# A change to a kernel

A Trainium2 kernel in raw Bass. Each change is traced through the code before it is run; then its result is given, and at the end why.

## The inputs

The reference program's inputs, by name, type and shape:

~~~text
L0_attn_x: float32 [4, 512, 512]
L0_attn_qkv: float32 [512, 1536]
L0_attn_o_proj: float32 [512, 512]
L0_attn_gamma: float32 [512]
L0_attn_beta: float32 [512]
L0_ffn_W1: float32 [2048, 512]
L0_ffn_W2: float32 [512, 2048]
L0_ffn_W3: float32 [2048, 512]
L1_attn_B: float32 [256, 512]
L1_attn_C: float32 [512, 256]
L1_attn_D: float32 [512]
L1_ffn_gate_w: float32 [1408, 512]
L1_ffn_up_w: float32 [1408, 512]
L1_ffn_down_w: float32 [512, 1408]
L1_ffn_gate_s: float32 [1408]
L1_ffn_up_s: float32 [1408]
L1_ffn_down_s: float32 [512]
~~~

## The kernel

This version passes the check below. Parts that the changes do not touch are left out, as marked.

~~~python
from contextlib import ExitStack
import numpy as np
import concourse.bass as bass
import concourse.mybir as mybir
from concourse.alu_op_type import AluOpType as ALU
F32 = mybir.dt.float32
F32R = mybir.dt.float32r
I32 = mybir.dt.int32
MAX = bass.bass_isa.ReduceOp.max
ACT = mybir.ActivationFunctionType
AX = mybir.AxisListType
P = 128
D = 512
KD = D // P
CH = 4
TOK = 512
# ... lines 17 to 19 left out
HB = 1408
# ... lines 21 to 25 left out
UNITS = {"A": HA // P, "B": HB // P}
BLOCKS = {"A": HA // P, "B": HB // P, "S": HS // P}
GROUPS = {"A": [(2 * g, 2 * g + 1) for g in range(HA // P // 2)],
          "B": [(0, 1, 2)] + [(2 * g + 1, 2 * g + 2) for g in range(1, HB // P // 2)],
          "S": [(0, 1)]}
W13_BASE = {"A": 0, "B": UNITS["A"], "S": UNITS["A"] + UNITS["B"]}
W2_BASE = {"A": 0, "B": BLOCKS["A"], "S": BLOCKS["A"] + BLOCKS["B"]}
PASSES = [("A", 0, 0), ("A", 0, 1), ("A", 2, 0), ("A", 2, 1), ("B", 3, 0), ("B", 3, 1), ("B", 5, 0), ("B", 5, 1)]
BEFORE_T, BEFORE_B, BEFORE_S = 2, 4, 6
W_OF = {"p1": 1, "p5": 3, "p6": 4, "p2": 2, "p7": 5, "p3": 6, "p4": 0}
FIRST_W, LATER_W, LAST_W = slice(2 * 128, 10 * 128), slice(10 * 128, 14 * 128), slice(0, 2 * 128)
X_OF = {"p1": 0, "p5": 1, "p6": 2, "p2": 3, "p7": 4, "p3": 5, "p4": 6}
BX, BY, BZ, BW, BV, RING = 0, 1, 2, 3, 4, 5
WARMING = 11
FW_PARTS = [(0, slice(i, i + 1)) for i in range(4)] + [(1, slice(0, 2)), (1, slice(2, 4)), (2, slice(0, 4)), (3, slice(0, 4))]
MIX_IN = (3, 4, 10, 12)
TWICE_IN, TURNED_EARLY = (12, 13, 14, 15), (13, 14, 15)
# ... lines 43 to 58 stand in the diff
        self.u0, self.v0, self.n, self.w2_0 = u0, v0, UNITS[kind], w2_0
        self.groups = GROUPS[kind]
        self.offset = 2 if no == 0 else 0
        self.open = (1, 2, self.n - 1) if kind == "B" else ()
        self.norms = NORMS.get(no, tuple(range(self.offset + 3, self.offset + 3 + PT // 2)))
        self.turn_slots = TURNS.get(no, tuple(range(self.offset + 4, self.offset + 4 + PT // 2)))
        self.downs = [[] for _ in range(self.n + 1)]
        self.turns = [[] for _ in range(self.n + 1)]
class Plan:
    def __init__(self):
# ... lines 69 to 74 stand in the diff
                self.turn += PT
                self.downs_before_t = self.d
                self.user = {}
            if no == BEFORE_S:
                self.state_space()
            self.add_pass(no)
    def use(self, key, banks):
        self.bank[key] = b = RING + 3 - banks + self.uses % banks
        self.free_by[key] = self.user.get(b)
        self.user[b] = key
        self.uses += 1
    def add_pass(self, no):
        kind, li, pair = PASSES[no]
        ps = Pass(no, kind, li, pair, self.u, self.u + (no >= BEFORE_S), self.w2)
        self.passes.append(ps)
        tiles = {s: [] for s in range(ps.n + 1)}
        split, newest = len(ps.groups) - 2 if kind == "B" else -1, {}
        for g, blocks in enumerate(ps.groups):
            for i in range(PT):
                if g != split or i < TT:
                    tiles[min(ps.n, blocks[-1] + 1 + i // TT)].append((g, i))
        for s in range(ps.n + 1):
            for g, i in tiles[s]:
                self.before[self.d] = newest.get(i)
                newest[i] = self.d
                if s == ps.n and kind == "B" and i < len(END_BANKS):
                    self.bank["d", self.d] = END_BANKS[i]
                    self.user[END_BANKS[i]] = ("d", self.d)
                    ps.downs[s].append((g, i, self.d))
                    self.d += 1
                else:
                    self.down(ps.downs[s], g, i, 3)
# ... lines 107 to 109 left out
            if no == BEFORE_T - 1:
                if s in TURNED_EARLY:
                    for j, b in enumerate((BV, BX)):
                        n = 2 * TURNED_EARLY.index(s) + j
                        self.bank["t", n] = b
                        ps.turns[s].append((n, n))
            elif no < len(PASSES) - 1 and s in ps.turn_slots:
                for j in range(2):
                    self.use(("n", self.turn), 3)
                    ps.turns[s].append((self.turn, 2 * ps.turn_slots.index(s) + j))
                    self.turn += 1
        if kind == "B":
# ... lines 122 to 128 stand in the diff
        for g, blocks in enumerate(ps.groups):
            for j, b in enumerate(blocks):
                for c in (0, 1):
                    self.hid_set[self.u + b, c] = (5 + c if j == 2 else j if c == 0 else 3 if j else 2 + 2 * (g % 2))
        self.u += ps.n
        self.w2 += BLOCKS[kind]
    def down(self, tiles, g, i, banks):
        self.use(("d", self.d), banks)
        tiles.append((g, i, self.d))
        self.d += 1
    def state_space(self):
# ... lines 140 to 146 left out
        for what, c, tiles in STATE_ORDER:
            for i in tiles:
                if what == "down":
                    self.down(self.s_downs[c], 0, TT * c + i, 4)
                elif what == "turn":
                    self.use(("s", TT * (c - 2) + i), 4)
                elif what == "next":
# ... lines 154 to 163 left out
def build(nc, t):
    plan = Plan()
# ... lines 166 to 171 left out
    with ExitStack() as ctx:
# ... lines 173 to 177 left out
        for region, size in (("x", 32 * KIB), ("xc", 56 * KIB), ("xs", 20 * KIB), ("w13", 28 * KIB), ("w2", 16 * KIB),
                             ("hid", 20 * KIB), ("sg", 6 * KIB), ("xn", 8 * KIB), ("sp", 16 * KIB), ("hds", 2 * KIB),
# ... lines 180 to 187 left out
        xs = at("xs", [P, 5, 2, TOK], F32, "xs")
# ... lines 189 to 191 left out
        hid_more = [at(f"hid_more{i}", [P, 2, TOK], F32R, "xs", (4 + 8 * i) * KIB) for i in range(2)]
        sg = at("sg", [P, 3, TOK], F32, "sg")
# ... lines 194 to 199 left out
        skip_row = at("skip_row", [P, D], F32, "xs", 16 * KIB)
        prep13 = at("prep13", [P, 2, 14 * P], F32R, "xs")
        prep2 = at("prep2", [P, 2, D], F32R, "xs", 14 * KIB)
# ... lines 203 to 211 left out
        xt_hi = [at(f"xt_hi{i}", [P, KD, TOK], F32R, r) for i, r in enumerate(("xs", "sp"))]
        xt_lo = [at(f"xt_lo{i}", [P, KD, TOK], F32R, r, 8 * KIB) for i, r in enumerate(("xs", "sp"))]
# ... lines 214 to 222 left out
        stage = [at(f"stage{j}", [P, D], F32, *((("sg", 0), ("sg", 2 * KIB), ("hid", 16 * KIB), ("hid", 18 * KIB))[j]))
# ... lines 224 to 242 left out
        up_s = small[:, 2 * KD + HB // P:]
# ... lines 244 to 262 left out
        assert misc[0] <= top
# ... lines 264 to 295 left out
        y_seeded, z_seeded, w_seeded, p5_kept, c22_ready = (sem("y_seeded"), sem("z_seeded"), sem("w_seeded"),
                                                            sem("p5_kept"), sem("c22_ready"))
        c11_read, c12_read, c21_read, c22_read = sem("c11_read"), sem("c12_read"), sem("c21_read"), sem("c22_read")
# ... lines 299 to 304 left out
        turn_ready, turned, sums_ready = sem("turn_ready"), sem("turned"), sem("sums_ready")
        xc_hi_ready, xc_ready = sem("xc_hi_ready"), sem("xc_ready")
# ... lines 307 to 319 left out
        T_UNITS = passes[BEFORE_T].u0
        T_DOWNS = plan.downs_before_t
        S_UNIT, S_W2 = plan.s_unit, plan.s_w2
        t_use = {("x", 1, 1): 0, ("q", 0, 0): 1, ("q", 0, 1): 2}
        for c in range(CH):
            extra = {0: [("x", 2, 0), ("q", 1, 0), ("x", 2, 1), ("q", 1, 1)],
                     1: [("x", 3, 0), ("q", 2, 0), ("x", 3, 1), ("q", 2, 1)],
                     2: [("s", 0, 0), ("q", 3, 0), ("s", 0, 1), ("q", 3, 1), ("s", 1, 0), ("s", 1, 1)], 3: []}[c]
            for key in [("v", c, 0), ("v", c, 1)] + extra:
# ... lines 329 to 334 left out
        for ps in passes[BEFORE_B:]:
            for s in range(2, ps.n):
                landed[(ps.v0 + s) % 2] += 1
                last_nth[ps.no, s] = landed[(ps.v0 + s) % 2]
# ... lines 339 to 342 left out
        def converted(no, m):
            return conv_base(no) + CONVERSIONS[no].index(m) + 1
        def turns_before(no):
            return PT * (no + 1 + (no >= BEFORE_S))
        def hid_of(u, c):
            h = plan.hid_set[u, c]
            return hid[:, h, :, :] if h < 5 else hid_more[h - 5][:, :, :]
        def seeds_before(ps):
            return PT * (ps.no - BEFORE_B)
        def ended_before(ps, i):
            return passes[ps.no - 1].downs[-1][i][2] + 1
        def after_ternary(ps, s):
# ... lines 355 to 364 stand in the diff
        def bank_tiles(b):
            return bank(b).rearrange("p (h k t) -> p h k t", h=2, k=2)
        def odd(n):
            return n < W13_BASE["B"] and n % 2 == 1
        def raw(n, r):
            return 8 + (r - 1) % 4 if odd(n) else r
        def raw_landed(n):
            if odd(n):
                return flat_in[1], 48 * (n // 2 + 1)
# ... lines 374 to 377 left out
        def w13_place(kind, s, name):
            return (W_OF[name] + 4) % 7 if kind == "A" and s % 2 else W_OF[name]
# ... lines 380 to 389 left out
        sources = [xs[:, 0, :, :], xn[:, 0:2, :], xs[:, 4, :, :], xs[:, 2, :, :], xs[:, 1, :, :], xs[:, 3, :, :],
                   xn[:, 2:4, :]]
        freeing = [p1_done, p5_done, p6_done, p2_done, p7_done, p3_done, p4_done]
        s_sources = [xs[:, 0, :, :], xs[:, 2, :, :], xs[:, 1, :, :], xs[:, 3, :, :]]
# ... lines 394 to 414 left out
        def stage_of(s, j):
            if s == 1:
                return xs[:, 4 - j // 2, j % 2, :]
            return stage[j][:, :] if s < 3 else x[:, 3 * TT + j, :]
        @block.sync
        def _(sp):
            def w13_part(v, block, cols, landed):
                sp.dma_start(w13[:, v % 2, 0, cols].bitcast(F32), w13_kept[block][:, cols]).then_inc(landed[v % 2], 16)
            def w13_load(v, block, second_before=None, with_low=True):
                if v < 2 * UNITS["A"]:
# ... lines 425 to 442 left out
            def w13_low_load(v, block):
                n = v - passes[1].v0
# ... lines 445 to 448 left out
            def w2_load(n, block):
# ... lines 450 to 453 left out
                if n < 2 * BLOCKS["A"]:
# ... lines 455 to 474 left out
            def w13_out(n):
# ... lines 476 to 478 left out
                elif W13_BASE["B"] <= n < W13_BASE["S"]:
# ... lines 480 to 563 left out
            for s in range(1, UNITS["A"]):
                if s + 1 < UNITS["A"]:
# ... lines 566 to 573 left out
            w13_load(passes[1].v0, 0)
            for ps in passes[1:]:
# ... lines 576 to 583 left out
                for s in range(ps.n):
                    early = ps.kind == "B" and s < 4
                    if s + 1 < ps.n:
                        w13_load(ps.v0 + s + 1, W13_BASE[ps.kind] + s + 1,
                                 ps.u0 + s - 1 if ps.kind == "B" and s else None, not early)
                    else:
                        w2_load(ps.w2_0 + s, W2_BASE[ps.kind] + s)
                        if ps.no + 1 < len(passes):
                            following = passes[ps.no + 1]
                            if following.no == BEFORE_S:
                                w13_load(S_UNIT, W13_BASE["S"])
                                for b in range(BLOCKS["S"]):
                                    w2_load(S_W2 + b, W2_BASE["S"] + b)
                            w13_load(following.v0, W13_BASE[following.kind])
                    if s + 1 < ps.n:
                        w2_load(ps.w2_0 + s, W2_BASE[ps.kind] + s)
                    if early:
                        w13_low_load(ps.v0 + s + 1, W13_BASE[ps.kind] + s + 1)
# ... lines 602 to 609 left out
                    if ps.no == BEFORE_S - 1 and s == 1:
                        sp.wait_ge(xc_ready, conv_base(ps.no) + 7)
# ... lines 612 to 624 left out
        def _(pe):
# ... lines 626 to 664 left out
            def bank_free(kind, n):
                user = plan.free_by[kind, n]
                if user:
                    pe.wait_ge(freed[user[0]], user[1] + 1)
            def product(ps, s, name, b, start, exact, done):
                v, w = ps.v0 + s, w13_place(ps.kind, s, name)
                if s == 0:
                    pe.wait_ge(xc_ready, converted(ps.no, X_OF[name]))
                for k in range(2):
                    ws = slice((2 * w + k) * P, (2 * w + k + 1) * P)
                    last = three(pe, bank(b), w13[:, v % 2, 0, ws], w13[:, v % 2, 1, ws], xc_hi[:, X_OF[name], k, :],
                                 xc_lo[:, X_OF[name], k, :], start and k == 0, k == 1, "a" if exact else None, not start)
                last.then_inc(done, 1)
# ... lines 678 to 685 stand in the diff
                    pe.wait_ge(w13_in[v % 2], nth(v - passes[1].v0, 2))
                    if ps.kind == "A":
# ... lines 688 to 693 stand in the diff
                    pe.wait_ge(t_free, len(t_use))
                if ps.no == BEFORE_S and s == 0:
                    pe.wait_ge(tanh_ready, 2 * CH)
                if after_ternary(ps, s):
                    pe.wait_ge(added, ended_before(ps, END_BANKS.index(BX)))
                if u:
                    pe.wait_ge(c11_read, u)
# ... lines 701 to 710 stand in the diff
                    pe.wait_ge(fw_out, 13)
                if ps.no == BEFORE_T and s == 0:
                    pe.wait_ge(att_added, TT * (CH - 1) + 1)
                if ps.no == BEFORE_S and s == 0:
                    user, n = plan.state_user[BV]
                    pe.wait_ge(freed[user], n + 1)
# ... lines 717 to 725 stand in the diff
                    rest_wait(ps, s)
                    if s > 1:
# ... lines 728 to 735 stand in the diff
            def group(ps, g, i, b, start, stop, exact, waits=False):
                blocks, c, ts = ps.groups[g], i // TT, slice(i % TT * P, (i % TT + 1) * P)
                for j, block in enumerate(blocks):
                    if waits:
                        pe.wait_ge(hid_ready, plan.lo_no[ps.u0 + block, c])
                    n, h = ps.w2_0 + block, hid_of(ps.u0 + block, c)
                    last = three(pe, bank(b), h[:, 0, ts], h[:, 1, ts], w2[:, n % 4, 0, :], w2[:, n % 4, 1, :],
                                 start and j == 0, stop and j == len(blocks) - 1, "b" if exact else None, not start)
                return last
            def group_wait(ps, g):
                for b in ps.groups[g]:
# ... lines 747 to 749 left out
                    else:
                        pe.wait_ge(w2_in[n % 4], nth(n - BLOCKS["A"], 4))
            def down(ps, g, i, d, exact):
                onto = ps.kind == "B" and g == len(ps.groups) - 1
# ... lines 754 to 759 left out
                group(ps, g, i, plan.bank["d", d], not onto, True, exact, i % TT == 0).then_inc(down_ready, 1)
            def fill(ps, tiles, exact):
                g = len(ps.groups) - 2
                group_wait(ps, g)
                for i in tiles:
                    pe.wait_ge(seeded, seeds_before(ps) + SEED_ORDER.index(i) + 1)
                    last = group(ps, g, i, plan.bank["d", ps.downs[-1][i][2]], False, False, exact,
# ... lines 767 to 769 left out
            def turn_tiles(ps, s):
                for n, tile in ps.turns[s]:
                    if ps.no == BEFORE_T - 1:
                        pe.wait_ge(p5_kept if plan.bank["t", n] == BV else c11_read, ps.u0 + s + 1)
# ... lines 774 to 779 left out
            def run(ps, exact=False):
                early = ps.no == BEFORE_T - 1
                for s in range(ps.n):
                    first_half(ps, s, exact)
                    if s == ps.n - 1:
                        if ps.kind == "B":
                            fill(ps, FILL_ORDER[:1], exact)
                        second_half(ps, s, exact)
# ... lines 788 to 792 left out
                    for k, (g, i, d) in enumerate(ps.downs[s]):
                        down(ps, g, i, d, exact)
                        if early and k == 0 and s < ps.n - 1:
                            turn_tiles(ps, s)
                    if s < ps.n - 1:
                        if not early:
                            turn_tiles(ps, s)
                        second_half(ps, s, exact)
                if ps.kind == "B":
                    fill(ps, FILL_ORDER[1:], exact)
                for g, i, d in ps.downs[ps.n]:
                    down(ps, g, i, d, exact)
            def state_up(c, j):
                b, v, m = 2 * (c % 2) + j, S_UNIT, s_blocks(c).start
                if c < 2:
                    pe.wait_ge(xc_ready, conv_base(BEFORE_S) - 4 + 2 * c + 2)
                    if j == 0:
                        pe.wait_ge(c11_read, S_UNIT)
                        pe.wait_ge(c22_ready, S_UNIT)
                        pe.wait_ge(w_seeded, S_UNIT)
                        pe.wait_ge(c12_read, S_UNIT)
                        pe.wait_ge(c21_read, S_UNIT)
# ... lines 815 to 818 left out
                if c == 0 and j == 0:
                    pe.wait_ge(w13_in[v % 2], nth(v - passes[1].v0, 2))
                    pe.wait_ge(w13_rest_in[v % 2], nth(v - passes[1].v0, 2))
                    pe.wait_ge(w13_lo_in[v % 2], nth(v - passes[1].v0, 2))
# ... lines 823 to 832 left out
            def state_down(c, i, d):
                ts = slice(i * P, (i + 1) * P)
                bank_free("d", d)
                if i == 0:
                    pe.wait_ge(hid_ready, plan.lo_no["s", c, 1])
                    for b in range(BLOCKS["S"]):
                        pe.wait_ge(w2_in[(S_W2 + b) % 4], nth(S_W2 + b - BLOCKS["A"], 4))
# ... lines 840 to 844 left out
            def state_space():
                pe.wait_ge(p5_kept, S_UNIT)
                n = plan.s_turn
                for what, c, tiles in STATE_ORDER:
# ... lines 849 to 852 left out
                    for i in tiles:
# ... lines 854 to 857 left out
                        elif what == "down":
                            state_down(c, i, plan.s_downs[c][i][2])
                        elif what == "next":
# ... lines 861 to 893 left out
            def p_transpose(c, i):
                pe.wait_ge(exp_ready, TT * c + i + 1)
                for k in range(i + 1):
                    last = pe.transpose(ps_[:, 4 + i, k * P:(k + 1) * P], sg[:, i % 2, k * P:(k + 1) * P], ident[:, :])
# ... lines 898 to 918 left out
            def attention():
# ... lines 920 to 930 left out
                for c in range(CH):
# ... lines 932 to 952 left out
                    elif c == 2:
# ... lines 954 to 959 left out
                    elif c == 2:
# ... lines 961 to 977 left out
            def ternary(exact):
                run(passes[4], exact)
                run(passes[5], exact)
                state_space()
                run(passes[6], exact)
                run(passes[7], exact)
# ... lines 984 to 1009 left out
        def _(act):
# ... lines 1011 to 1017 left out
            def fw_scale(s, j):
# ... lines 1019 to 1021 left out
                copy(stage_of(s, j), bank((BX if s < 3 else BV) + j), AF.Copy, scale=0.5 * HA ** -0.5).then_inc(fw_out, 1)
# ... lines 1023 to 1036 left out
            def normalise(event, tile, out):
                i = event % CH * TT + tile
                act.wait_ge(rstd_ready, event + 1)
                return copy(out, x[:, i, :], AF.Identity, bias=shift[:, i:i + 1], scale=rstd[:, i:i + 1])
# ... lines 1041 to 1046 left out
            def convert(ps, m):
                if ps.no == BEFORE_S and m in (0, 3):
                    act.wait_ge(turned, turns_before(ps.no) - TT)
                elif m in (0, 3, 4, 5):
                    act.wait_ge(turned, turns_before(ps.no))
                if m and (ps.no, m) != (BEFORE_S, 3):
                    act.wait_ge(sums_ready, 4 * ps.no + {1: 3, 2: 2, 3: 2, 4: 2, 5: 2, 6: 4}[m])
                if ps.no == 0:
                    act.wait_ge(mix_stored[0], 16)
                    act.wait_ge(fw_full, 12)
                    act.wait_ge(att_lo_done, 2 * KD + 1)
                elif ps.no == BEFORE_T:
                    act.wait_ge(*attention_frees(m))
                elif ps.no == BEFORE_S:
                    if m == 3:
                        act.wait_ge(state_done, 4)
                    else:
                        act.wait_ge(p4_done, S_UNIT + 1)
                else:
                    act.wait_ge(freeing[m], ps.v0 if m == 6 else ps.u0)
                copy(xc_hi[:, m, :, :], sources[m], AF.Copy).then_inc(xc_hi_ready, 1)
            def state_convert(m):
                act.wait_ge(turned, turns_before(BEFORE_S) - PT)
                act.wait_ge(freeing[m], S_UNIT)
                copy(xc_hi[:, m, :, :], s_sources[m], AF.Copy).then_inc(xc_hi_ready, 1)
            def w13_split(n):
# ... lines 1073 to 1080 left out
                else:
                    if n == W13_BASE["B"]:
                        act.wait_ge(xc_ready, 14)
# ... lines 1084 to 1087 left out
            def w2_split(n):
                act.wait_ge(w2raw_in[n % 2], nth(n, 2))
                if n < BLOCKS["A"]:
# ... lines 1091 to 1096 left out
                else:
                    if n == LAST_W2:
                        act.wait_ge(w13_ready, W13_BASE["S"] + 1)
                    elif n > BLOCKS["A"]:
# ... lines 1101 to 1113 left out
            def affine(tiles):
                for k in range(KD):
                    part = ps_[:, tiles, k * P:(k + 1) * P]
                    last = copy(part, part, AF.Identity, bias=beta[:, k:k + 1], scale=gamma[:, k:k + 1])
# ... lines 1118 to 1133 left out
            def second_norm(h):
                act.wait_ge(rstd2_ready, h + 1)
                if 0 < h < 4 or h >= 6:
                    act.wait_ge(tt_ready, 2 * h if h < 4 else 2 * h - 2)
                for j in range(2):
                    copy(t_tile(2 * h + j), first_norm_tile(h, j), AF.Identity, bias=shift2[:, 2 * (h % 2) + j:2 * (h % 2) + j + 1],
                         scale=rstd2[:, 2 * (h % 2) + j:2 * (h % 2) + j + 1]).then_inc(xnb_ready, 1)
            def seed_y(u):
                act.wait_ge(p1_done, u + 1)
                if u:
                    act.wait_ge(c22_ready, u)
# ... lines 1145 to 1153 stand in the diff
                else:
                    act.wait_ge(scratch_done[1], 48)
                copy(own(u), bank(BV), AF.Copy).then_inc(p5_kept, 1)
            def gate_scale(ps, s):
                return gate_s[:, s:s + 1] if ps.kind == "B" else 1.0
            def hid_high(u, c):
                act.wait_ge(c21_read if c == 0 else c22_read, u + 1)
                if u == 0:
                    act.wait_ge(mix_stored[1], 16)
                if plan.hid_set[u, c] >= 5:
                    act.wait_ge(xc_ready, conv_base(next(ps.no for ps in passes if ps.u0 <= u < ps.u0 + ps.n)) + 7)
                copy(hid_of(u, c)[:, 0, :], own(u) if c else sg[:, 0, :], AF.Copy).then_inc(hid_hi_ready, 1)
            def norm_pair(ps, k):
                first = [n for r in ps.turns for n, _ in r][0]
                for tile in (2 * k, 2 * k + 1):
# ... lines 1169 to 1172 left out
                    else:
                        act.wait_ge(xc_ready, conv_base(ps.no) + 7)
                    normalise(norm_event(ps) + tile // TT, tile % TT, xn[:, tile % TT, :]).then_inc(xn_ready, 1)
            def silu_c11(ps, s):
                u = ps.u0 + s
# ... lines 1178 to 1183 left out
                copy(sg[:, 0, :], bank(BX), AF.Silu, scale=gate_scale(ps, s)).then_inc(c11_read, 1)
# ... lines 1185 to 1191 left out
            def silu_c12(ps, s):
                u = ps.u0 + s
# ... lines 1194 to 1196 left out
                if u == S_UNIT:
                    act.wait_ge(skip_done, 2 * PT)
                copy(other(u), bank(BZ), AF.Silu, scale=gate_scale(ps, s)).then_inc(c12_read, 1)
            def up_slot(ps, s):
                u, following = ps.u0 + s, follower(ps)
                last, preparing = s == ps.n - 1, ps.no == 1 and 1 <= s <= UNITS["B"] + 1
                seed_y(u)
                if u == 2:
                    w2_split(0)
                    w2_split(1)
                    hid_high(u - 1, 1)
                if s:
                    hid_high(u - 1, 0)
                if u == 0:
                    convert(ps, 4)
                keep_p5(u)
# ... lines 1213 to 1216 left out
                elif ps.no == 0 and s + 1 < UNITS["A"]:
# ... lines 1218 to 1238 left out
                elif s in ps.norms:
# ... lines 1240 to 1242 left out
                if ps.no != BEFORE_T - 1:
                    for n, tile in ps.turns[s]:
                        if tile == 0:
                            act.wait_ge(xc_ready, conv_base(ps.no) + 7)
# ... lines 1247 to 1258 left out
                if last:
                    hid_high(u, 0)
# ... lines 1261 to 1264 left out
                    act.wait_ge(down_ready, ps.downs[s][-1][2] + 1)
                if u != 1:
                    hid_high(u, 1)
# ... lines 1268 to 1279 left out
            def seed(ps, i):
                _, _, d = ps.downs[-1][i]
                if plan.bank["d", d] >= RING:
                    user, n = plan.free_by["d", d]
                    act.wait_ge(freed[user], n + 1)
                else:
                    reader = {BX: c11_read, BV: p5_kept, BZ: c12_read, BY: c22_ready, BW: c21_read}[plan.bank["d", d]]
                    act.wait_ge(reader, ps.u0 + ps.n)
                act.wait_ge(added, plan.before[d] + 1)
                copy(bank(plan.bank["d", d]), y[:, i, :], AF.Copy).then_inc(seeded, 1)
            def convert_next(ps, m):
                if follower(ps):
                    convert(follower(ps), m)
# ... lines 1293 to 1315 stand in the diff
                    turn_out(n, tile, plan.bank["n", n])
                if s == ps.n - 2:
                    seed(ps, 5)
                    seed(ps, 6)
# ... lines 1320 to 1325 stand in the diff
            def ternary_end(ps):
                u = ps.u0 + ps.n - 1
                seed(ps, 0)
                seed(ps, 1)
                seed(ps, 4)
                hid_high(u, 0)
                convert_next(ps, 1)
                seed(ps, 2)
                act.wait_ge(fill_done, ps.no - BEFORE_B + 1)
                hid_high(u, 1)
# ... lines 1336 to 1338 left out
            def tail(ps):
                following, m = follower(ps), 4
                for _ in ps.downs[ps.n]:
# ... lines 1342 to 1344 left out
            def tanh(c, blocks=(0, 1)):
                for j in blocks:
                    if (c, j) == (CH - 1, 1):
                        act.wait_ge(p4_done, S_UNIT + 1)
                    else:
                        act.wait_ge(state_done, 2 * c + j + 1)
                    act.wait_ge(hid_ready, plan.lo_no["s", c - 1, j] if c else plan.lo_no[S_UNIT - 1, 0])
                    copy(sg[:, j, :], bank(2 * (c % 2) + j), AF.Tanh).then_inc(tanh_ready, 1)
# ... lines 1353 to 1355 left out
                    copy(hid[:, 2 * (c % 2) + j, 0, :], sg[:, j, :], AF.Copy).then_inc(hid_hi_ready, 1)
# ... lines 1357 to 1368 left out
            def state_high(c):
                for i in range(TT):
                    n = TT * (c - 2) + i
                    act.wait_ge(sturn_ready, n + 1)
                    act.wait_ge(p4_done, S_UNIT)
# ... lines 1374 to 1377 left out
            def state_space():
# ... lines 1379 to 1389 left out
                act.wait_ge(xc_ready, conv_base(BEFORE_S))
# ... lines 1391 to 1404 left out
            def numerators(c, i):
# ... lines 1406 to 1409 left out
                copy(sg[:, i % 2, 0:n], ps_[:, 4 + i, 0:n], AF.Exp, bias=negmax[:, i:i + 1], scale=SCORE_SCALE,
# ... lines 1411 to 1482 left out
            copy(neg_had, had_raw[:, :], AF.Copy, scale=-1.0).then_inc(had_ready, 1)
# ... lines 1484 to 1520 left out
            for ps in passes:
# ... lines 1522 to 1525 left out
                for s in range(ps.n):
                    if ps.kind == "A":
# ... lines 1528 to 1530 left out
                if ps.kind == "A":
# ... lines 1532 to 1535 left out
        def _(pool):
# ... lines 1537 to 1581 left out
            def state_skip(c, i):
# ... lines 1583 to 1588 left out
                else:
                    skip(s_tile(c, i), x[:, TT * c + i, :], sg[:, 2, :])
# ... lines 1591 to 1625 left out
            for k in FINISHED_BY_POOL:
                _, i, d = passes[-1].downs[-1][k]
# ... lines 1628 to 1630 left out
        def _(dve):
# ... lines 1632 to 1701 left out
            def sums(ps, step):
                b11, b12, b21, b22, t2 = (xs[:, n, :, :] for n in range(5))
                if step == 0:
                    dve.wait_ge(turned, turns_before(ps.no))
                    tt(b12, b22, b12, ALU.subtract).then_inc(sums_ready, 1)
                elif step == 1:
                    dve.wait_ge(sums_ready, 4 * ps.no + 1)
                    if ps.no == BEFORE_S:
                        dve.wait_ge(skip_done, 2 * PT)
                    tt(t2, b12, b11, ALU.add).then_inc(sums_ready, 1)
                elif step == 2:
                    dve.wait_ge(sums_ready, 4 * ps.no + 2)
                    if ps.no == 1:
                        dve.wait_ge(mix_split_kept, 16 * len(MIX_IN))
                    tt(xn[:, 0:2, :], b22, t2, ALU.subtract).then_inc(sums_ready, 1)
                else:
                    tt(xn[:, 2:4, :], b21, t2, ALU.subtract).then_inc(sums_ready, 1)
            def convert(ps, m):
                dve.wait_ge(xc_hi_ready, converted(ps.no, m))
                tt(xc_lo[:, m, :, :], sources[m], xc_hi[:, m, :, :], ALU.subtract).then_inc(xc_ready, 1)
            def state_convert(m):
                dve.wait_ge(xc_hi_ready, conv_base(BEFORE_S) - 4 + m + 1)
                tt(xc_lo[:, m, :, :], s_sources[m], xc_hi[:, m, :, :], ALU.subtract).then_inc(xc_ready, 1)
# ... lines 1725 to 1733 left out
            def w13_split(n):
                dve.wait_ge(w13_hi_ready, n + 1)
                out = w13[:, n % 2, :, :] if n < UNITS["A"] else prep13
                tt(out[:, 1, :], w13_source(n), out[:, 0, :], ALU.subtract).then_inc(w13_ready, 1)
            def w2_split(n):
                dve.wait_ge(w2_hi_ready, n + 1)
                out = w2[:, n % 4, :, :] if n < BLOCKS["A"] else prep2_last if n == LAST_W2 else prep2
                hi, lo = out[:, 0, :], out[:, 1, :]
                tt(lo, w2_in_raw[:, n % 2, :], hi, ALU.subtract).then_inc(w2_ready, 1)
            def add_tile(ps, g, i, d):
                at_x, b = x[:, PT * ps.pair + i, :], bank(plan.bank["d", d])
                dve.wait_ge(down_ready, d + 1)
                if ps.kind != "B":
                    tt(at_x, b, at_x, ALU.add).then_inc(added, 1)
                elif g == 0:
                    if ps.no > BEFORE_B:
                        dve.wait_ge(x_final, PT * (ps.no - BEFORE_B - 1) + i + 1)
                    nc.vector.tensor_copy(y[:, i, :], b).then_inc(added, 1)
                elif g < len(ps.groups) - 1:
# ... lines 1753 to 1761 left out
            def finish(ps, half):
                for _, i, d in ps.downs[ps.n][TT * half:TT * (half + 1)]:
# ... lines 1764 to 1767 left out
            def hid_low(u, c):
                low((u, c), hid_of(u, c), own(u) if c else sg[:, 0, :])
            def seed_z(u):
                dve.wait_ge(p6_done, u + 1)
                dve.wait_ge(p5_kept, u + 1)
                if u:
                    dve.wait_ge(c12_read, u)
                else:
                    dve.wait_ge(fw_out, 11)
                tt(bank(BZ), bank(BY), own(u), ALU.add).then_inc(z_seeded, 1)
# ... lines 1778 to 1794 stand in the diff
                    dve.wait_ge(stats2_ready, h)
                for j in range(2):
                    last = nc.vector.bn_stats(stats2[:, j, :], first_norm_tile(h, j))
                link(last)
                if h:
                    dve.wait_ge(rstd2_ready, h)
                for j in range(2):
                    last = nc.vector.bn_aggr(meanvar2[:, j, :], stats2[:, j, :])
                last.then_inc(stats2_ready, 1)
# ... lines 1804 to 1810 left out
            def up_slot(ps, s):
                u, following, last = ps.u0 + s, follower(ps), s == ps.n - 1
# ... lines 1813 to 1815 left out
                seed_z(u)
# ... lines 1817 to 1820 left out
                elif ps.no == 0 and s + 1 < UNITS["A"]:
# ... lines 1822 to 1828 left out
                if last:
# ... lines 1830 to 1834 left out
                    sum_c22(u)
                    gated(ps, s)
                    hid_low(u, 0)
                at = s - ps.offset - 1
                for k, (g, i, d) in enumerate(ps.downs[s]):
# ... lines 1840 to 1847 left out
                if last:
                    hid_low(u, 1)
                if not ps.downs[s]:
# ... lines 1851 to 1859 left out
                if not last:
                    sum_c22(u)
                    if preparing and s == 1:
                        w2_split(W2_BASE["B"])
                    gated(ps, s)
# ... lines 1865 to 1867 left out
                    hid_low(u, 1)
                    hid_low(u, 0)
                if ps.no == 0 and s != 1 and s + 2 < UNITS["A"]:
                    w13_sums(s + 2)
                if ps.no == 1 and s == 0:
                    w13_sums(UNITS["A"])
# ... lines 1874 to 1879 left out
            def middle(ps, s, at):
# ... lines 1881 to 1886 left out
                elif ps.no < len(passes) - 1 and 0 <= at < 4:
# ... lines 1888 to 1890 left out
            def tail(ps):
                following, m = follower(ps), 4
                tiles = ps.downs[ps.n]
# ... lines 1894 to 1899 left out
            def extra(ps, s, n):
                late, final, tiles = (table[ps.no].get(s, ()) for table in (LATE, FINISH, STATS))
                if n < len(late):
                    if ps.no == BEFORE_S:
                        if late[n] >= 2:
                            state_term(late[n])
                        state_add(CH - 1, late[n])
                    else:
                        add_tile(passes[ps.no - 1], *passes[ps.no - 1].downs[-1][late[n]])
                    return
                n -= len(late)
                if n < len(final):
                    finish_tile(passes[ps.no - 1], *passes[ps.no - 1].downs[-1][final[n]][1:])
                    return
                n -= len(final)
                if n < len(tiles) and tiles[n] is not None:
                    if ps.no == BEFORE_S - 1:
                        dve.wait_ge(x_final, tiles[n] + 1)
                    if ps.no == BEFORE_S:
                        dve.wait_ge(added, plan.s_downs[2 + tiles[n] // TT][tiles[n] % TT][2] + 1)
                    norm_stat(tiles[n] % TT)
            def convert_next(ps, m):
                if follower(ps):
# ... lines 1923 to 1950 stand in the diff
                    extra(ps, s, k + 1)
                if follower(ps) and s in LAST_SUMS:
                    sums(follower(ps), LAST_SUMS[s])
                sum_c22(u)
                gated(ps, s)
                if last:
                    hid_low(u, 0)
                    convert_next(ps, 1)
                    hid_low(u, 1)
                elif s + 1 in ps.open:
                    hid_low(u, 1)
# ... lines 1962 to 1970 stand in the diff
                    if follower(ps) and k == len(END_BANKS):
                        break
                    add_tile(ps, *tile)
                    if follower(ps) and k in (1, 3, 4):
                        convert_next(ps, m)
                        m += 1
                    if ps.no == BEFORE_S - 1:
                        if k == 1:
                            convert_next(ps, 2)
# ... lines 1980 to 1989 left out
            def state_low(c, j):
                low(("s", c, j), hid[:, 2 * (c % 2) + j, :, :], sg[:, j, :])
# ... lines 1992 to 2196 left out
            for ps in passes:
# ... lines 2198 to 2201 left out
                for s in range(ps.n):
                    if ps.kind == "A":
# ... lines 2204 to 2206 left out
                if ps.kind == "A":
# ... lines 2208 to 2210 left out
def kernel(**inputs):
# ... lines 2212 to 2250 left out
    t = {k: nc.dram_tensor(f"in_{k}", v.shape, F32, kind="ExternalInput").ap() for k, v in arrays.items()}
    t["out"] = nc.dram_tensor("out_x", (P, CH * TT, D), F32, kind="ExternalOutput").ap()
# ... lines 2253 to 2256 left out
~~~

## The check

Each version is built for the chip and then run in the instruction-level simulator with its race detector on. The run must end, and the outputs must be finite and agree with the reference within bounds. A version can fail by a data race, a semaphore race, a deadlock, NaN or inf, wrong values, a read of memory that it has not written, or a refusal by the build. The simulator fills memory that was never written with NaN and refuses most reads of bytes that still belong to an earlier tile.

## Change 1, to the kernel above

~~~diff
--- before.py
+++ after.py
@@ -43,16 +43,17 @@
 END_BANKS = (BX, BV, BY, BW, BZ)
 SEED_ORDER = (5, 6, 7, 0, 1, 4, 2, 3)
 FILL_ORDER = (5, 6, 7, 4)
-LATE = {4: {}, 5: {0: (5,), 1: (6, 7)}, 6: {0: (1,), 1: (2, 3)}, 7: {0: (5,), 1: (6, 7)}}
-FINISH = {4: {}, 5: {1: (0,), 2: (1, 2, 3), 3: (4,), 4: (5, 6, 7)}, 6: {}, 7: {1: (0,), 2: (1, 2, 3), 3: (4, 5, 6, 7)}}
-STATS = {4: {0: (0,), 1: (1, 2, 3), 2: (4, 5, 6), 3: (7,)}, 5: {3: (0, 1, 2, 3), 4: (4, 5), 5: (None, None, 6, 7)},
-         6: {2: (0, 1, 2, 3), 3: (4, 5, 6, 7)}, 7: {}}
+LATE = {4: {}, 5: {0: (5, 6, 7)}, 6: {0: (1,), 1: (2,), 2: (3,)}, 7: {0: (5, 6, 7)}}
+FINISH = {4: {}, 5: {1: (0, 1), 2: (2, 3), 3: (4,), 4: (5, 6, 7)}, 6: {}, 7: {1: (0, 1), 2: (2, 3), 3: (4, 5, 6, 7)}}
+STATS = {4: {0: (0, 1), 1: (2, 3), 2: (4, 5), 3: (6, 7)}, 5: {3: (0, 1, 2, 3), 4: (4, 5), 5: (None, None, 6, 7)},
+         6: {3: (0, 1, 2, 3), 4: (4, 5), 5: (None, None, 6, 7)}, 7: {}}
 FIRST_SUMS, LAST_SUMS = {8: 0, 9: 2}, {8: 1, 9: 3}
 FINISHED_BY_POOL = (0, 2, 4, 6)
-NORMS = {4: (3, 4, 5, 6), 5: (4, 5, 6, 7), 6: (3, 4, 5, 6), 7: ()}
+NORMS = {4: (3, 4, 5, 6), 5: (4, 5, 6, 7), 6: (4, 5, 6, 7), 7: ()}
 CONVERSIONS = {no: (3, 0, 2, 1, 4, 5, 6) if no == BEFORE_S else tuple(range(7)) for no in range(len(PASSES))}
 FIRST_CONVERSION = {5: 6, 6: 5, 7: 6}
-TURNS = {4: (4, 5, 6, 7), 5: (5, 6, 7, 8), 6: (4, 5, 6, 7), 7: ()}
+TURNS = {4: (4, 5, 6, 7), 5: (5, 6, 7, 8), 6: (5, 6, 7, 8), 7: ()}
+AHEAD = (0, 1, 2)
 class Pass:
     def __init__(self, no, kind, li, pair, u0, v0, w2_0):
         self.no, self.kind, self.li, self.pair = no, kind, li, pair
@@ -69,6 +70,7 @@
         self.passes, self.bank, self.free_by, self.user = [], {}, {}, {}
         self.lo_no, self.hid_set, self.w2_slot_free, self.before = {}, {}, {}, {}
         self.u = self.w2 = self.d = self.lo = self.uses = 0
+        self.own, self.other, self.spare = [], [], 2
         self.turn = PT
         for no in range(len(PASSES)):
             if no == BEFORE_T:
@@ -122,7 +124,15 @@
             for b in ps.groups[split]:
                 self.w2_slot_free[self.w2 + b + 4] = self.d - 1
         for s in range(ps.n):
-            first_is_0 = s == ps.n - 1 or kind == "B" and s + 1 not in ps.open
+            if not self.own:
+                own, other = 0, 1
+            elif kind == "B" and s - 1 in AHEAD:
+                own, other, self.spare = self.spare, self.own[-1], self.other[-1]
+            else:
+                own, other = self.other[-1], self.own[-1]
+            self.own.append(own)
+            self.other.append(other)
+            first_is_0 = s == ps.n - 1 or kind == "B" and (s in AHEAD or s + 1 not in ps.open)
             for c in (0, 1) if first_is_0 else (1, 0):
                 self.lo += 1
                 self.lo_no[self.u + s, c] = self.lo
@@ -355,10 +365,12 @@
             return s == 0 and ps.no > BEFORE_B and ps.no != BEFORE_S
         def lo_before(u, c):
             return plan.lo_no["s", CH - 1, c] if u == S_UNIT else plan.lo_no[u - 1, c]
+        unit_buffers = [sg[:, 1, :], sg[:, 2, :], xs[:, 0, 0, :]]
+        assert plan.own[S_UNIT - 1:S_UNIT + 1] == [1, 0]
         def own(u):
-            return sg[:, 1 + u % 2, :]
+            return unit_buffers[plan.own[u]]
         def other(u):
-            return sg[:, 2 - u % 2, :]
+            return unit_buffers[plan.other[u]]
         def xs_cols(tile):
             c, i = tile // TT, tile % TT
             return xs[:, c:c + 3:2, :, i * P:(i + 1) * P]
@@ -678,8 +690,8 @@
             def rest_wait(ps, s):
                 v = ps.v0 + s
                 pe.wait_ge(w13_rest_in[v % 2], nth(v - passes[1].v0, 2))
-            def first_product(ps, s, exact):
-                u, v = ps.u0 + s, ps.v0 + s
+            def weights_wait(ps, s, exact):
+                v = ps.v0 + s
                 if ps.no == 0:
                     pe.wait_ge(w13_ready, s + 1)
                 else:
@@ -688,6 +700,9 @@
                         rest_wait(ps, s)
                     if not exact:
                         pe.wait_ge(w13_lo_in[v % 2], nth(v - passes[1].v0, 2))
+            def first_product(ps, s, exact):
+                u = ps.u0 + s
+                weights_wait(ps, s, exact)
                 if ps.no == BEFORE_T - 1 and s - 1 in TURNED_EARLY:
                     pe.wait_ge(xt_ready, 2 * TURNED_EARLY.index(s - 1) + 2)
                 if ps.no == BEFORE_T and s == 0:
@@ -701,10 +716,9 @@
                 else:
                     pe.wait_ge(fw_out, 9)
                 product(ps, s, "p1", BX, True, exact, p1_done)
-            def first_half(ps, s, exact):
+            def fifth_product(ps, s, exact):
                 u = ps.u0 + s
-                if ps.kind == "A" or s == 0:
-                    first_product(ps, s, exact)
+                weights_wait(ps, s, exact)
                 if u:
                     pe.wait_ge(p5_kept, u)
                 else:
@@ -717,9 +731,16 @@
                 if after_ternary(ps, s):
                     pe.wait_ge(added, ended_before(ps, END_BANKS.index(BV)))
                 product(ps, s, "p5", BV, True, exact, p5_done)
-                pe.wait_ge(y_seeded, u + 1)
+            def first_half(ps, s, exact):
+                if ps.kind == "A" or s == 0:
+                    first_product(ps, s, exact)
+                if ps.kind == "A" or s - 1 not in AHEAD:
+                    fifth_product(ps, s, exact)
+                pe.wait_ge(y_seeded, ps.u0 + s + 1)
                 product(ps, s, "p6", BY, False, exact, p6_done)
                 product(ps, s, "p2", BX, False, exact, p2_done)
+                if ps.kind == "B" and s in AHEAD:
+                    fifth_product(ps, s + 1, exact)
             def second_half(ps, s, exact):
                 u = ps.u0 + s
                 if ps.kind == "B":
@@ -728,8 +749,11 @@
                         pe.wait_ge(w13_last_in[(ps.v0 + s) % 2], 16 * last_nth[ps.no, s])
                 pe.wait_ge(z_seeded, u + 1)
                 product(ps, s, "p7", BY, False, exact, p7_done)
+                ahead = ps.kind == "B" and s in AHEAD
+                if ahead:
+                    first_product(ps, s + 1, exact)
                 product(ps, s, "p3", BZ, False, exact, p3_done)
-                if ps.kind == "B" and s + 1 < ps.n:
+                if ps.kind == "B" and s + 1 < ps.n and not ahead:
                     first_product(ps, s + 1, exact)
                 pe.wait_ge(w_seeded, u + 1)
                 product(ps, s, "p4", BW, False, exact, p4_done)
@@ -1145,9 +1169,14 @@
                 else:
                     act.wait_ge(fw_out, 10)
                 copy(bank(BY), bank(BX), AF.Copy).then_inc(y_seeded, 1)
-            def keep_p5(u):
+            def keep_p5(u, ps=None):
                 act.wait_ge(p5_done, u + 1)
-                if u == S_UNIT:
+                if ps and u == ps.u0 + 1:
+                    act.wait_ge(xc_ready, converted(ps.no, 0))
+                    act.wait_ge(sums_ready, 4 * ps.no + 2)
+                elif ps:
+                    act.wait_ge(c22_read, u - 1)
+                elif u == S_UNIT:
                     act.wait_ge(hid_ready, lo_before(u, 1))
                 elif u:
                     act.wait_ge(c22_read, u)
@@ -1293,23 +1322,27 @@
                 elif ps.no == BEFORE_S - 1 and m < 4:
                     state_convert(m)
             def ternary_slot(ps, s):
-                u, last = ps.u0 + s, s == ps.n - 1
+                u, last, ahead = ps.u0 + s, s == ps.n - 1, s in AHEAD
                 if after_ternary(ps, s):
                     act.wait_ge(added, ended_before(ps, END_BANKS.index(BY)))
-                seed_y(u)
-                if s in ps.open:
+                if s - 1 not in AHEAD:
+                    seed_y(u)
+                if last:
                     hid_high(u - 1, 1)
                 elif s:
                     hid_high(u - 1, 0)
-                    hid_high(u - 1, 1)
-                keep_p5(u)
+                    if not ahead:
+                        hid_high(u - 1, 1)
+                if s - 1 not in AHEAD:
+                    keep_p5(u)
                 if ps.no == BEFORE_S and s == 0:
                     convert(ps, 6)
-                if s in ps.open:
+                if last:
                     hid_high(u - 1, 0)
-                if last:
                     convert_next(ps, 0)
                 silu_c11(ps, s)
+                if s and ahead:
+                    hid_high(u - 1, 1)
                 if s in ps.norms:
                     norm_pair(ps, ps.norms.index(s))
                 for n, tile in ps.turns[s]:
@@ -1320,6 +1353,9 @@
                 if after_ternary(ps, s):
                     act.wait_ge(added, ended_before(ps, END_BANKS.index(BW)))
                 seed_w(u)
+                if ahead:
+                    keep_p5(u + 1, ps)
+                    seed_y(u + 1)
                 silu_c12(ps, s)
                 if s == ps.n - 2:
                     seed(ps, 7)
@@ -1778,17 +1814,23 @@
             def sum_c22(u):
                 dve.wait_ge(w_seeded, u + 1)
                 tt(own(u), bank(BY), own(u), ALU.add).then_inc(c22_ready, 1)
-            def gated(ps, s):
-                u = ps.u0 + s
-                scale = up_s[:, s:s + 1] if ps.kind == "B" else 1.0
+            def up_scale(ps, s):
+                return up_s[:, s:s + 1] if ps.kind == "B" else 1.0
+            def gated_second(ps, s):
+                u, scale = ps.u0 + s, up_scale(ps, s)
                 dve.wait_ge(c12_read, u + 1)
                 dve.wait_ge(c22_ready, u + 1)
                 nc.vector.scalar_tensor_tensor(own(u), own(u), scale, other(u), ALU.mult,
                                                ALU.mult).then_inc(c22_read, 1)
+            def gated_first(ps, s):
+                u, scale = ps.u0 + s, up_scale(ps, s)
                 dve.wait_ge(c11_read, u + 1)
                 dve.wait_ge(p4_done, ps.v0 + s + 1)
                 nc.vector.scalar_tensor_tensor(sg[:, 0, :], bank(BW), scale, sg[:, 0, :], ALU.mult,
                                                ALU.mult).then_inc(c21_read, 1)
+            def gated(ps, s):
+                gated_second(ps, s)
+                gated_first(ps, s)
             def second_stats(h):
                 dve.wait_ge(fn_ready, 2 * h + 2)
                 if h:
@@ -1923,28 +1965,45 @@
                     convert(follower(ps), m)
                 elif ps.no == BEFORE_S - 1 and m < 4:
                     state_convert(m)
+            def ahead_slot(ps, s):
+                u = ps.u0 + s
+                if s:
+                    gated_first(ps, s - 1)
+                seed_z(u)
+                if s:
+                    hid_low(u - 1, 0)
+                    gated_second(ps, s - 1)
+                    hid_low(u - 1, 1)
+                else:
+                    if ps.no > BEFORE_B:
+                        for m in range(FIRST_CONVERSION[ps.no], 7):
+                            convert(ps, m)
+                    extra(ps, s, 0)
+                sum_c22(u)
+                for n in range(0 if s else 1, 3):
+                    extra(ps, s, n)
+                if s + 1 not in AHEAD:
+                    gated(ps, s)
+                    hid_low(u, 0)
+                    hid_low(u, 1)
             def ternary_slot(ps, s):
                 u, last = ps.u0 + s, s == ps.n - 1
                 if after_ternary(ps, s):
                     dve.wait_ge(added, ended_before(ps, END_BANKS.index(BZ)))
+                if s in AHEAD:
+                    ahead_slot(ps, s)
+                    return
                 if follower(ps) and s in FIRST_SUMS:
                     sums(follower(ps), FIRST_SUMS[s])
                 behind = bool(ps.downs[s]) and s not in ps.open
                 if behind:
                     add_tile(ps, *ps.downs[s][0])
                 seed_z(u)
-                if s in ps.open:
+                if last:
                     hid_low(u - 1, 0)
-                    if not ps.downs[s - 1]:
-                        extra(ps, s - 1, 2)
-                if s == 0 and ps.no > BEFORE_B:
-                    for m in range(FIRST_CONVERSION[ps.no], 7):
-                        convert(ps, m)
                 extra(ps, s, 0)
                 if last:
                     convert_next(ps, 0)
-                elif not ps.downs[s]:
-                    extra(ps, s, 1)
                 for k, (g, i, d) in enumerate(ps.downs[s]):
                     if k or not behind:
                         add_tile(ps, g, i, d)
@@ -1962,9 +2021,6 @@
                 else:
                     hid_low(u, 0)
                     hid_low(u, 1)
-                    if not ps.downs[s]:
-                        extra(ps, s, 2)
-                        extra(ps, s, 3)
             def ternary_end(ps):
                 tiles, m = ps.downs[-1], 2
                 for k, tile in enumerate(tiles):
~~~

### Trace

1. Hunks in order, without judgement.
- Tables: `LATE`, `FINISH` and `STATS` move DVE work between slots. `NORMS[6]` goes from (3,4,5,6) to (4,5,6,7), `TURNS[6]` from (4,5,6,7) to (5,6,7,8). `AHEAD = (0, 1, 2)` is new.
- Plan: lists `own` and `other`, index `spare`; `first_is_0` changes hid order for s in AHEAD.
- `own(u)`/`other(u)`: a third buffer, `xs[:, 0, 0, :]`.
- PE: `weights_wait` and `fifth_product` split out; p5 and p1 of unit s+1 (BV, BX) move earlier in AHEAD slots.
- ACT: `keep_p5(u, ps)` gets new waits; in AHEAD slots keep_p5 and seed_y of u+1 come before silu_c12.
- DVE: `gated` is split; `ahead_slot` replaces slots 0..2; some `extra` calls are removed.

2. Buffer rotation. The A passes alternate 0,1. `TURNED_EARLY` ending at 15 suggests 16 units per A pass, so unit 64 has own 0, other 1. Pass 4: s=1 own 2, other 0, spare 1; s=2 own 1, other 2, spare 0; s=3 own 0, other 1, spare 2; s=4 own 1; alternating to s=10 own 1. Pass 5 repeats this and ends on 1, and unit 86 has 0. The build check `plan.own[S_UNIT - 1:S_UNIT + 1] == [1, 0]` holds.

3. Is the third buffer dead when first written? `xs[:, 0, 0, :]` lies in b11, read by conversion 0 and by sums step 1. `keep_p5(u+1, ps)` at u0+1 waits `converted(ps.no, 0)` and `sums_ready` 4*no+2, which covers both. Unit u0+2 writes other(u0), last read by gated_second(0); the wait is `c22_read >= u - 1` = u0+1. Unit u0+3 writes own(u0), also other(u0+1); the wait is u0+2, i.e. gated_second(1). `hid_more` starts at 4 KiB of the same region, clear of these first 2 KiB. The next turns into xs start in slot 4, after ACT's hid_high(3,1) has waited c22_read of unit 3. These orders close.

4. AHEAD slots for a cycle. PE slot 0: p1(0), p5(0), p6(0), p2(0), p5(1), p7(0), p1(1), p3(0), p4(0). ACT: seed_y(0), keep_p5(0), silu_c11(0), seed_w(0), keep_p5(1), seed_y(1), silu_c12(0). DVE: seed_z(0), conversions, sum_c22(0). seed_y(1) needs p1(1) and c22_ready(0); p1(1) needs c11_read(0), which comes earlier on ACT; sum_c22(0) needs w_seeded, also earlier. No cycle. Slot 1 on DVE: gated_first(0) needs p4(0); seed_z(1) needs p6(1), fed by the early seed_y(1); hid_low(0,0) then frees sg[0]; gated_second(0) lets hid_high(0,1) go. Slot 2 ends with hid_low(2,0), which waits for ACT slot 3's hid_high(2,0); that needs gated(2), already issued.

5. Order of the hid counts. Units 0, 1 and 2 go 0 then 1 on both engines, as `first_is_0` says; s=9 goes 1 then 0, split into slot 10; s=10 goes 0 then 1. They agree. The inner waits of silu_c11, silu_c12 and seed_w are left out; other(u) is still own(u-1) everywhere.

6. Table coverage. `ahead_slot` calls extras 0,1,2. Pass 5 slot 0 has late 5,6,7: three. Slot 1 has two finishes, slot 2 two. Slot 3 has four downs, hence extras 0..4, for one finish and four stats. Slot 4 has 3+2. Nothing is lost. Pass 6: stats 0..3 in slot 3, 4 and 5 in slot 4, 6 and 7 in slot 5; norms in slots 4..7 follow them. `state_term` is left out.

7. `TURNS[6]` against the consumer of the turns. In pass 6 the last pair, tiles 6 and 7, is now turned in slot 8. DVE's `ternary_slot` opens with `if follower(ps) and s in FIRST_SUMS: sums(follower(ps), FIRST_SUMS[s])`, and `FIRST_SUMS` is {8: 0, 9: 2}. Step 0 runs `dve.wait_ge(turned, turns_before(ps.no))`, with no = 7: 8*(7+1+1) = 72. All turns up to then are 8 at the start, 8 in each of passes 0..6 (56) and 8 for the state: 72. So both slot-8 turns are required.

8. Pass 5 already used slots 5..8; does that make it safe? `convert_next` reads `if follower(ps): ... elif ps.no == BEFORE_S - 1`, so follower is false for pass 5 and the sums line does not run there. For pass 6 the follower is pass 7, whose conversions must be made. Pass 4 has a follower, but its turns end in slot 7. Pass 6 alone now has a turn in the slot where DVE first waits for them all.

9. Can PE reach those turns while DVE waits? PE slot 8 issues p6(8), p2(8), the downs, `turn_tiles`, then p7. Groups are (0,1,2),(3,4),(5,6),(7,8),(9,10); group (5,6) puts tiles 0..3 in slot 7 and 4..7 in slot 8, so four downs. Downs and turns share three banks through `self.use(..., 3)`. The sequence is slot 7: d0 d1 d2 d3 n0 n1; slot 8: e0 e1 e2 e3 m0 m1. A bank's previous user is three back: e0 after d3, e1 after n0, e2 after n1, all freeable from slot 7. e3 follows e0, and `bank_free` waits `freed["d"]` for e0, which only DVE's `add_tile` in slot 8 gives.

10. That add comes after `sums` in DVE's program: the `behind` add_tile stands below the sums line. DVE waits for turned 72; the turns m0 and m1 stand behind e3 on PE; e3 waits for e0 to be added. m0 and m1 would themselves also need e1 and e2 added. The circle is closed on every schedule. In the old table the last turns were in slot 7, so 72 was reached from slot 7's work and slot 8's DVE start could pass.

11. Weights for the early products. p1 is place 1 and p5 place 3, both inside `FIRST_W` (places 1..4), which `weights_wait` covers through `w13_in`; p7, p3 and p4 keep `rest_wait` and `w13_last_in`. The low load for s+1 is queued in sync iteration s; its inner waits are left out. The previous pass's BX and BV waits stay with s=0. No earlier fault is seen.

12. Weighing: the rotation and the early products are ordered by printed waits. The certain fault is the pass 6 circle in slot 8 among DVE's sums wait, PE's fourth down and the last two turns. No race or wrong value is found ahead of it. The forecast is a deadlock.

Verdict before the run: it deadlocks (chance of passing: 4 in 100).

### Result

The version deadlocked.

~~~text
DeadlockException: Deadlock detected!
simulate(): machine quiescent with 20 timeline(s) still parked — deadlock:
  core 0 I-10429: parked on SemWait { wait: SyncWait { sync_type: semaphore, id: 200, ant_name: Some("added"), wait_mode: sem_ge_imm, wait_value: Some(365), wait_reg: None }, receive_overhead_ns: 29 }
  core 0 I-1147: parked on SemWait { wait: SyncWait { sync_type: semaphore, id: 185, ant_name: Some("p4_done"), wait_mode: sem_ge_imm, wait_value: Some(96), wait_reg: None }, receive_overhead_ns: 0 }
  core 0 I-18723: parked on SemWait { wait: SyncWait { sync_type: semaphore, id: 208, ant_name: Some("turn_ready"), wait_mode: sem_ge_imm, wait_value: Some(71), wait_reg: None }, receive_overhead_ns: 8 }
  core 0 I-19485: parked on SemWait { wait: SyncWait { sync_type: semaphore, id: 200, ant_name: Some("added"), wait_mode: sem_ge_imm, wait_value: Some(409), wait_reg: None }, receive_overhead_ns: 35 }
[cut]
~~~

## Trying a fix

Steps 9 and 10 found this circle. Fourth down 367 waits for `added` 365, the add of 364; turn 70 stays behind it, hence `turn_ready` 71. The DVE needs `turned` 72 first. The first sums must follow slot 8's adds; moving them keeps the new `TURNS[6]`.

~~~diff
--- before.py
+++ after.py
@@ -1994,6 +1994,4 @@
                     ahead_slot(ps, s)
                     return
-                if follower(ps) and s in FIRST_SUMS:
-                    sums(follower(ps), FIRST_SUMS[s])
                 behind = bool(ps.downs[s]) and s not in ps.open
                 if behind:
@@ -2009,4 +2007,6 @@
                         add_tile(ps, g, i, d)
                     extra(ps, s, k + 1)
+                if follower(ps) and s in FIRST_SUMS:
+                    sums(follower(ps), FIRST_SUMS[s])
                 if follower(ps) and s in LAST_SUMS:
                     sums(follower(ps), LAST_SUMS[s])
~~~

All four adds of slot 8 now precede the wait for 72, so the PE can issue down 367 and turns 70 and 71, and ACT can write them out before it needs `sum_c22(8)`. The sums keep their order 0, 1, 2, 3, and conversion 0 comes only in slot 10. The risk is a fault later in pass 6 or in pass 7, which the deadlock hid, or one in a left-out wait. Chance of passing: 83 in 100.

The patched version passed the check.

The pass confirms that the circle was the only fault the check finds. The fault is cured, though the patched version was not run on a chip. Slot 8 needs only its first three adds before step 0, so the cause's "must follow slot 8's adds" asks one too many. Passes 4 and 6 give up the early start of steps 0 and 2. Moving pass 6's last turns back to slot 7 would be another place to break the circle. `turn_out` and `freed` are left out, so the try inferred both.

## Why change 1 failed

An engine that runs in order must not wait for a count of some work while an instruction behind that wait frees a bank that the counted work needs. The rule follows from the printed waits: turns and downs share three banks through `self.use(..., 3)`. Before the change `TURNS[6]` ended in slot 7, which protected the `sums` line at the head of slot 8. A chip would hang too (not run): the Trainium skill's page "Debugging Trainium Hangs" names unsatisfiable semaphore waits as a cause, and these waits are in the code.

The trace in hindsight. The forecast of the trace was right, by the true cause. Steps 7, 9 and 10 decided it.

Step 3's "The next turns into xs start in slot 4" is true of pass 4 only; `TURNS` starts at 5 for passes 5 and 6 in the failing version. Step 9's slot list "p6(8), p2(8)" omits p5(8), which comes first since 7 is not in `AHEAD`. Step 4's "Slot 2 ends with hid_low(2,0)" leaves out `hid_low(u, 1)`, which `ahead_slot` issues last. Step 7's 8 turns in pass 1 are not numbered in that pass: the plan adds them as `self.turn += PT` at `BEFORE_T`, so its total of 72 stands. Step 1's "`first_is_0` changes hid order for s in AHEAD" holds for s = 0 and 1 only: 3 is not in `ps.open`, so unit 2 went 0 then 1 before the change too. None of these touches the circle.

Step 8 inferred `follower` from `convert_next`, and step 9 took `freed["d"]` to be DVE's add; both definitions are left out, and the message fits the latter. Step 2's 16 units per A pass was also inferred, and the message fits it. The patched version keeps the change's tables and its early products, and passes.

To carry over. When a table moves work to a later slot, find on each engine the first wait for a count that includes the moved work, and check whether the in-order engine that must produce it first needs a bank freed by an instruction behind that wait.
